# A change to a kernel

A Trainium2 kernel in raw Bass. Each change is traced through the code before it is run; then its result is given, and at the end why.

## The inputs

From the reference program:

~~~python
kernel_name = 'mk_decoder_preln_d1_seqx_r4_e6a87b'
~~~

The reference program's inputs, by name, type and shape:

~~~text
x: float32 [4, 512, 512]
ctx_2048: float32 [4, 512, 512]
L0_attn_Wk: float32 [512, 512]
L0_attn_Wv: float32 [512, 512]
L0_attn_Wr: float32 [512, 512]
L0_attn_Wo: float32 [512, 512]
L0_attn_tm_k: float32 [1, 1, 512]
L0_attn_tm_v: float32 [1, 1, 512]
L0_attn_tm_r: float32 [1, 1, 512]
L0_attn_time_decay: float32 [512]
L0_attn_time_first: float32 [512]
L0_attn_ln_g: float32 [512]
L0_attn_ln_b: float32 [512]
L0_xattn_w: float32 [512]
L0_xattn_u: float32 [512]
L0_ffn_gate_w: float32 [1408, 512]
L0_ffn_up_w: float32 [1408, 512]
L0_ffn_down_w: float32 [512, 1408]
L0_ffn_gate_s: float32 [1408]
L0_ffn_up_s: float32 [1408]
L0_ffn_down_s: float32 [512]
~~~

## The kernel

This version passes the check below. Parts that the changes do not touch are left out, as marked.

~~~python
from contextlib import ExitStack
import concourse.bass as bass
from concourse import mybir
F32 = mybir.dt.float32
F32R = mybir.dt.float32r
F32R_LOST = (1 << 12) - 1
I32 = mybir.dt.int32
AXIS_X = mybir.AxisListType.X
ALU = mybir.AluOpType
ACT = mybir.ActivationFunctionType
P = 128
EPS = 1e-5
LN2 = 0.6931471805599453
DEN_SHIFT = 31
EXP_SET = "natural_log_exp_and_others"
SILU_SET = "silu_and_others"
TM_K, TM_V, TM_R, DECAY, FIRST, LN_G, LN_B, XW, XU = range(9)
N_VEC = 9
def decoder_layer(nc, x, ctx_t, wk_t, wv_t, wr_t, wo_t, vecs_in, gate_t, up_t, down_t, ffn_scales, down_s, out):
    B, T, D = x.shape
    I = gate_t.shape[1]
    C = D // P
    TB = T // P
    NI = I // P
    HALF = T // 2
    HB = HALF // P
    NU = 2 * NI
    NB = 4
    uses = [(s, c) for s in ("turn1", "r") for c in range(C)]
    uses += [(s, c) for c in range(C) for s in ("k", "v")]
    uses += [(s, c) for s in ("turn2", "return2", "wo", "turn3", "y", "turn4") for c in range(C)]
    USES = len(uses)
    assert C == TB == NB and USES % NB == 0
    def use(s, c):
        return uses.index((s, c))
    ctx = ExitStack()
    with ctx:
        def sb(name, *shape, dt=F32):
            return ctx.enter_context(nc.sbuf_tensor("t_" + name, [P, *shape], dt))
        wk, wv, wr, wo = (sb(n, C, D) for n in ("wk", "wv", "wr", "wo"))
        gate, up = sb("gate", C, I, dt=F32R), sb("up", C, I, dt=F32R)
        down = sb("down", NI, D, dt=F32R)
# ... lines 43 to 45 left out
        ident = sb("ident", P)
# ... lines 47 to 53 left out
        xres = sb("xres", TB, D)
        xf = sb("xf", TB, D)
        z = sb("z", TB, D)
        zt = sb("zt", C, T + 1)
        mixk = sb("mixk", C, T)
        mixv = sb("mixv", C, T)
        tanh_r = sb("tanh_r", C, T)
        z4h, z4l = sb("z4h", C, T, dt=F32R), sb("z4l", C, T, dt=F32R)
        slot = sb("slot", 2, 4, T)
# ... lines 63 to 72 left out
        stats = sb("stats", TB, 6)
# ... lines 74 to 78 left out
        wkv = zt
        bank = [ctx.enter_context(nc.psum_tensor(f"bank{j}", [P, T], F32)) for j in range(NB)]
        gu = [ctx.enter_context(nc.psum_tensor(f"gu{j}", [P, 2, HALF], F32)) for j in range(2)]
        dacc = [ctx.enter_context(nc.psum_tensor(f"dacc{j}", [P, D], F32)) for j in range(HB)]
        per, head = {}, {}
        def sem(name, count, before=0):
            s = ctx.enter_context(nc.semaphore(name))
            per[s.name], head[s.name] = count, before
            return s
        x_in, ctx_in = sem("x_in", 16), sem("ctx_in", 16)
        filled = sem("filled", USES)
        stat_done, aggr_done = sem("stat_done", 4 * TB), sem("aggr_done", 4 * TB)
        veps_done, rstd_done = sem("veps_done", 4), sem("rstd_done", 4)
        nmr_done = sem("nmr_done", 1)
        z_done = sem("z_done", 3 * TB)
        zn_done = sem("zn_done", TB)
        zt_done = sem("zt_done", C)
        diff_done = sem("diff_done", C)
        mix_done = sem("mix_done", 3 * C)
        tanh_done = sem("tanh_done", C)
# ... lines 99 to 109 left out
        wkv_done = sem("wkv_done", 2 * C)
        lnt_done, rw_done = sem("lnt_done", C), sem("rw_done", C)
        x1_done, xf_done = sem("x1_done", TB), sem("xf_done", TB)
# ... lines 113 to 123 left out
        w_in = {n: sem(f"{n}_in", 0) for n in ("wr", "wk", "wv", "wo", "gate", "up", "down")}
        ident_done, const_done, pre_act, pre_dve = (
            sem("ident_done", 0), sem("const_done", 0), sem("pre_act", 0), sem("pre_dve", 0))
        def need(eng, s, b, k):
            v = b * per[s.name] + k + head[s.name]
            if isinstance(v, int) and v <= 0:
                return
            eng.wait_ge(s, v)
        def need_filled(eng, b, s, c):
            need(eng, filled, b, use(s, c) + 1)
        READ = {"turn1": zt_done, "r": tanh_done, "k": gap_done, "v": newv_done, "turn2": zn_done,
                "return2": lnt_done, "wo": x1_done, "turn3": ks_done, "y": xf_done, "turn4": z4l_done}
        def need_drained(eng, b, s, c):
            n = use(s, c)
            before, k = uses[n - NB]
            need(eng, READ[before], b if n >= NB else b - 1, k + 1)
        A_STEPS = ["stat1", "turn1", "mix_r", "project_r", "mix_kv", "kv0", "kv1", "front0"]
        for c in range(C):
            A_STEPS += [f"back{c}"] + [f"kv{c + 2}"] * (c + 2 < C) + [f"front{c + 1}"] * (c + 1 < C) + [f"fin{c}"]
        A_STEPS += ["turn2", "stat2", "return2", "rw", "wo", "x1", "stat3", "turn3", "xfront0"]
        for c in range(C):
            A_STEPS += [f"xback{c}"] + [f"xfront{c + 1}"] * (c + 1 < C) + [f"xfin{c}"]
        A_STEPS += ["y", "xf", "stat4", "turn4", "z4"]
        AHEAD = {"stat1": 2, "mix_r": 2, "back3": 2, "stat2": 2, "return2": 2, "stat3": 2,
                 "xback0": 2, "xfin0": 2, "xfin1": 2, "xfin2": 2, "xfin3": 2}
        def ffn_unit(u):
            steps = [f"up{v}" for v in range(2)] + ["silu0"] if u == 0 else []
            steps += [f"prod{u}"] + ([f"rest{u - 1}"] if u else []) + [f"high{u}"]
            steps += [f"silu{u + 1}"] if u + 1 < NU else []
            steps += [f"up{u + 2}"] if u + 2 < NU else []
            steps += [f"down{u - 1}"] if u else []
            if u == NI:
                steps += ["out0"]
            if u == NU - 1:
                steps += [f"rest{u}", f"down{u}", "out1"]
            return steps
        F_STEPS = [s for u in range(NU) for s in ffn_unit(u)]
        def overlapped():
            steps, u = [], 0
            for s in A_STEPS:
                for _ in range(AHEAD.get(s, 0)):
                    steps += ffn_unit(u)
                    u += 1
                steps.append(s)
            assert u == NU
            return steps
        ORDER_AF = overlapped()
        def run_first(step):
            for s in A_STEPS:
                step(s, 0, None)
                if s == "turn3":
                    step("weigh", 0, None)
                if s == "y":
                    step("flag", 0, None)
        def run_rest(eng, step):
            with eng.Fori(1, B) as b:
                for s in ORDER_AF:
                    step(s, b, b - 1)
            for s in F_STEPS:
                step(s, None, B - 1)
        def run(eng, step):
            run_first(step)
            run_rest(eng, step)
        block = ctx.enter_context(nc.Block())
        @block.sync
        def _(sp):
            sp.dma_start(vecs[:, :, :], vecs_in.rearrange("p (n c) -> p n c", c=C)).then_inc(vec_in, 16)
            def load_x(b):
                need(sp, xf_done, b, 0)
                src = x[b, :, :] if isinstance(b, int) else x[bass.ds(b, 1), :, :].rearrange("a t d -> (a t) d")
                sp.dma_start(xres[:, :, :], src.rearrange("(n p) d -> p n d", p=P)).then_inc(x_in, 16)
            def load_ctx(b):
                need_filled(sp, b, "v", C - 1)
                src = ctx_t[b, :, :] if isinstance(b, int) else ctx_t[bass.ds(b, 1), :, :].rearrange("a d t -> (a d) t")
                sp.dma_start(ctxt[:, :, :], src.rearrange("(c p) t -> p c t", p=P)).then_inc(ctx_in, 16)
            load_x(0)
            for name, tile, src in (("wr", wr, wr_t), ("wk", wk, wk_t), ("wv", wv, wv_t), ("wo", wo, wo_t)):
                sp.dma_start(tile[:, :, :], src.rearrange("(c p) e -> p c e", p=P)).then_inc(w_in[name], 16)
            sp.dma_start(fsc[:, :, :], ffn_scales.rearrange("p (n i) -> p n i", i=NI)).then_inc(stored[0], 16)
            sp.dma_start(dsb[:, :], down_s.to_broadcast([P, D])).then_inc(stored[1], 16)
            ffn_w = (("gate", gate, gate_t), ("up", up, up_t), ("down", down, down_t))
            raw = {n: nc.dram_tensor(f"{n}_words", src.shape, F32, kind="Internal").ap() for n, _, src in ffn_w}
            for name, _, src in ffn_w:
                sp.dma_start(raw[name], src).then_inc(raw_in[name], 16)
            for name, tile, _ in ffn_w:
                sp.wait_ge(raw_in[name], 16)
                sp.dma_start(tile[:, :, :].bitcast(F32), raw[name].rearrange("(c p) i -> p c i", p=P)).then_inc(w_in[name], 16)
            def step(s, b, f):
                if s == "stat1" and not (isinstance(b, int) and b == 0):
                    load_x(b)
                if s == "back3":
                    load_ctx(b)
                if s.startswith("out"):
                    for j in range(HB):
                        n = int(s[3:]) * HB + j
                        need(sp, o_done, f, n + 1)
                        dst = out[f, :, :] if isinstance(f, int) else out[bass.ds(f, 1), :, :].rearrange("a t d -> (a t) d")
                        sp.dma_start(dst[n * P:(n + 1) * P, :], otile[:, n % 2, :]).then_inc(stored[n % 2], 16)
            run(sp, step)
            for j in range(2):
                need(sp, stored[j], B, 0)
        @block.gpsimd
        def _(pool):
            pool.memset(ident[:, :], 0.0).then_inc(ident_done, 1)
            pool.wait_ge(ident_done, 1)
            pool.affine_select(out=ident[:, :], in_=ident[:, :], compare_op=ALU.not_equal, fill=1.0,
                               base=0, pattern=[[-1, P]], channel_multiplier=1).then_inc(ident_done, 1)
            pool.memset(mhalf[:, :], -0.5).then_inc(ident_done, 1)
            pool.wait_ge(ident_done, 3)
            def step(s, b, f):
                if s.startswith("stat"):
                    k = int(s[4:])
                    need(pool, veps_done, b, k)
                    pool.tensor_tensor(rstd[:, :], veps[:, :], mhalf[:, :], ALU.pow).then_inc(rstd_done, 1)
            run(pool, step)
        @block.tensor
        def _(pe):
            pe.wait_ge(ident_done, 2)
            def turn(b, s, tiles):
                for m in range(NB):
                    need_drained(pe, b, s, m)
                    for k in range(NB):
                        last = pe.transpose(bank[m][:, k * P:(k + 1) * P], tiles(m, k), ident[:, :])
                    last.then_inc(filled, 1)
            def project(b, s, w, c, src):
                need_drained(pe, b, s, c)
                for k in range(C):
                    last = pe.matmul(bank[use(s, c) % NB][:, :], w[:, k, c * P:(c + 1) * P], src[:, k, :],
                                     start=(k == 0), stop=(k == C - 1))
                last.then_inc(filled, 1)
            def down_unit(u, f, exact):
                hf, i = divmod(u, NI)
                need(pe, hh_done, f, u + 1)
                need(pe, hl_done, f, u + 1)
                if i == 0 and hf:
                    need(pe, oscaled, f, hf * HB)
                for j in range(HB):
                    for part in (hh, hl):
                        last = pe.matmul(dacc[j][:, :], as_read(part[:, u % 3, j * P:(j + 1) * P], exact),
                                         as_read(down[:, i, :], exact), start=(i == 0 and part is hh),
                                         stop=(i == NI - 1 and part is hl))
                last.then_inc(downed, 1)
            def as_read(ap, exact):
                return ap if exact else ap.bitcast(F32)
            def step(s, b, f):
                first = isinstance(b, int) and b == 0
                if s in ("turn1", "turn3", "turn4"):
                    need(pe, z_done, b, {"turn1": TB, "turn3": 2 * TB, "turn4": 3 * TB}[s])
                    turn(b, s, lambda m, k: z[:, k, m * P:(m + 1) * P])
                elif s == "project_r":
                    if first:
                        pe.wait_ge(w_in["wr"], 16)
                    need(pe, mix_done, b, C)
                    for c in range(C):
                        project(b, "r", wr, c, z)
                elif s.startswith("kv"):
                    c = int(s[2:])
                    if first and c == 0:
                        pe.wait_ge(w_in["wk"], 16)
                    if c == 0:
                        need(pe, mix_done, b, 2 * C)
                    project(b, "k", wk, c, mixk)
                    if first and c == 0:
                        pe.wait_ge(w_in["wv"], 16)
                    if c == 0:
                        need(pe, mix_done, b, 3 * C)
                    project(b, "v", wv, c, mixv)
                elif s == "turn2":
                    need(pe, wkv_done, b, C)
                    turn(b, s, lambda m, k: wkv[:, k, 1 + m * P:1 + (m + 1) * P])
                elif s == "return2":
                    need(pe, zn_done, b, TB)
                    turn(b, s, lambda m, k: z[:, k, m * P:(m + 1) * P])
                elif s == "wo":
                    if first:
                        pe.wait_ge(w_in["wo"], 16)
                    need(pe, rw_done, b, C)
                    for m in range(TB):
                        need_drained(pe, b, s, m)
                        for k in range(C):
                            last = pe.matmul(bank[m][:, :], mixk[:, k, m * P:(m + 1) * P], wo[:, k, :],
                                             start=(k == 0), stop=(k == C - 1))
                        last.then_inc(filled, 1)
                elif s == "y":
                    need(pe, wkv_done, b, 2 * C)
                    turn(b, s, lambda m, k: wkv[:, k, 1 + m * P:1 + (m + 1) * P])
                elif s == "flag":
                    pe.wait_ge(inexact_done, 1)
                    pe.matmul(gu[0][0:1, 0, 0:1], inexact[:, :], ones[:, :], start=True, stop=True).then_inc(summed, 1)
            def ffn_step(s, f, exact):
                if s.startswith("up"):
                    u = int(s[2:])
                    hf, i = divmod(u, NI)
                    if u == 0:
# ... lines 318 to 321 left out
                    for side, w in enumerate((gate, up)):
                        for k in range(C):
                            for part in (z4h, z4l):
                                last = pe.matmul(gu[u % 2][:, side, :], as_read(w[:, k, i * P:(i + 1) * P], exact),
                                                 as_read(part[:, k, hf * HALF:(hf + 1) * HALF], exact),
                                                 start=(k == 0 and part is z4h), stop=(k == C - 1 and part is z4l))
                    last.then_inc(gu_filled[u % 2], 1)
                elif s.startswith("down"):
                    down_unit(int(s[4:]), f, exact)
# ... lines 331 to 338 left out
        def _(act):
            loaded = []
            def table(name):
                if loaded[-1:] != [name]:
                    act.preload_act_table_set(name)
                    loaded.append(name)
# ... lines 345 to 348 left out
            act.activation(keep[:, :], keep[:, :], ACT.Exp).then_inc(pre_act, 1)
            act.activation(s_old[:, :], s_old[:, :], ACT.Exp, scale=-1.0).then_inc(pre_act, 1)
            act.wait_ge(stored[0], 16)
            def split_h(u, f):
                need(act, h_done, f, u + 1)
                if u >= 3:
                    need(act, downed, f, u - 2)
                act.activation(hh[:, u % 3, :], h[:, u % 3, :], ACT.Copy).then_inc(hh_done, 1)
            def step(s, b, f):
                if s == "stat1":
                    table(EXP_SET)
                elif s == "turn1":
                    for c in range(C):
                        need_filled(act, b, s, c)
                        act.activation(zt[:, c, 1:], bank[c][:, :], ACT.Copy).then_inc(zt_done, 1)
                elif s == "project_r":
                    table(SILU_SET)
                    for c in range(C):
                        need_filled(act, b, "r", c)
                        act.activation(tanh_r[:, c, :], bank[c][:, :], ACT.Tanh, scale=0.5).then_inc(tanh_done, 1)
                elif s.startswith("front"):
                    c = int(s[5:])
                    table(EXP_SET)
                    for m, sign in enumerate((-1.0, 1.0, 1.0, -1.0)):
                        need(act, arg_done, b, 4 * c + m + 1)
                        act.activation(slot[:, c % 2, m, :], slot[:, c % 2, m, :], ACT.Exp, scale=sign).then_inc(exp_done, 1)
                elif s.startswith("back"):
                    c = int(s[4:])
                    table(EXP_SET)
                    need(act, den_done, b, c + 1)
                    act.activation(slot[:, c % 2, 1, :], slot[:, c % 2, 0, :], ACT.Ln, scale=2.0 ** -DEN_SHIFT).then_inc(log_done, 1)
                    need(act, log_done, b, c + 1)
                    act.activation(slot[:, c % 2, 1, :], slot[:, c % 2, 1, :], ACT.Exp, scale=-1.0,
                                   bias=den_bias[:, :]).then_inc(rec_done, 1)
                elif s == "stat2":
                    need(act, nmr_done, b, 1)
                    for t in range(TB):
                        need_filled(act, b, "turn2", t)
                        act.activation(z[:, t, :], bank[t][:, :], ACT.Identity, scale=rstd[:, t:t + 1],
                                       bias=nmr[:, t:t + 1]).then_inc(zn_done, 1)
                elif s == "rw":
                    for c in range(C):
                        need_filled(act, b, "return2", c)
                        act.activation(mixk[:, c, :], bank[c][:, :], ACT.Identity, scale=half_g[:, c:c + 1],
                                       bias=half_b[:, c:c + 1]).then_inc(lnt_done, 1)
                elif s.startswith("xfront"):
                    c = int(s[6:])
                    table(EXP_SET)
                    need(act, ks_done, b, c + 1)
                    act.activation(slot[:, c % 2, 1, 1:], slot[:, c % 2, 0, 1:], ACT.Exp, bias=c_new[:, c:c + 1]).then_inc(xexp_done, 1)
                    act.activation(slot[:, c % 2, 3, :], slot[:, c % 2, 0, :], ACT.Exp).then_inc(xexp_done, 1)
                elif s.startswith("xback"):
                    c = int(s[5:])
                    table(EXP_SET)
                    need(act, den_done, b, C + c + 1)
                    act.activation(slot[:, c % 2, 1, :], slot[:, c % 2, 3, :], ACT.Ln).then_inc(log_done, 1)
                    need(act, log_done, b, C + c + 1)
                    act.activation(slot[:, c % 2, 1, :], slot[:, c % 2, 1, :], ACT.Exp, scale=-1.0).then_inc(rec_done, 1)
                elif s == "z4":
                    table(EXP_SET)
                    for c in range(C):
                        need_filled(act, b, "turn4", c)
                        act.activation(z4h[:, c, :], bank[c][:, :], ACT.Copy).then_inc(z4h_done, 1)
                elif s.startswith("silu"):
                    u = int(s[4:])
                    table(SILU_SET)
                    need(act, gu_filled[u % 2], f, u // 2 + 1)
                    act.activation(silu[:, u % 2, :], gu[u % 2][:, 0, :], ACT.Silu,
                                   scale=fsc[:, 0, u % NI:u % NI + 1]).then_inc(silu_done, 1)
                elif s.startswith("high"):
                    split_h(int(s[4:]), f)
            run(act, step)
        @block.vector
        def _(dve):
# ... lines 423 to 430 left out
            dve.wait_ge(const_done, 1)
            dve.tensor_tensor_scan(ramp[:, :], gap[:, :], gap[:, :], -1.0, ALU.add, ALU.mult).then_inc(const_done, 1)
            dve.wait_ge(vec_in, 16)
            dve.tensor_scalar(neg_wp[:, :], vecs[:, XW, :], 0.0, -1.0, ALU.max, ALU.mult).then_inc(const_done, 1)
            dve.tensor_scalar(keep[:, :], vecs[:, XW, :], 0.0, None, ALU.min).then_inc(const_done, 1)
            dve.wait_ge(const_done, 4)
            dve.tensor_tensor(bonus[:, :], vecs[:, XU, :], neg_wp[:, :], ALU.subtract).then_inc(const_done, 1)
            dve.wait_ge(const_done, 5)
            dve.tensor_scalar(ew[:, :], vecs[:, DECAY, :], 88.0, None, ALU.min)
            dve.tensor_scalar(c_new[:, :], bonus[:, :], 0.0, None, ALU.min)
            dve.tensor_scalar(half_g[:, :], vecs[:, LN_G, :], 0.5, None, ALU.mult)
            dve.tensor_scalar(half_b[:, :], vecs[:, LN_B, :], 0.5, None, ALU.mult)
            dve.tensor_scalar(s_old[:, :], bonus[:, :], 0.0, None, ALU.max).then_inc(pre_dve, 1)
            dve.wait_ge(pre_act, 3)
            dve.tensor_scalar(nw[:, :], ew[:, :], -1.0, None, ALU.mult).then_inc(const_done, 1)
            dve.wait_ge(const_done, 6)
            dve.wait_ge(stored[0], 16)
            dve.wait_ge(stored[1], 16)
            def normalise_stats(b, k, tile, ready):
                for t in range(TB):
                    ready(t)
                    dve.bn_stats(stats[:, t, :], tile(t)).then_inc(stat_done, 1)
                need(dve, stat_done, b, (k + 1) * TB)
                dve.memset(scrap[:, 0:1], 0.0)
                for t in range(TB):
                    dve.bn_aggr(mv[:, t, :], stats[:, t, :]).then_inc(aggr_done, 1)
                need(dve, aggr_done, b, (k + 1) * TB)
                dve.tensor_scalar(veps[:, :], mv[:, :, 1], EPS, None, ALU.add).then_inc(veps_done, 1)
                need(dve, rstd_done, b, k + 1)
            def normalise(b, k, src):
                for t in range(TB):
                    dve.tensor_scalar(z[:, t, :], src[:, t, :], mv[:, t, 0:1], rstd[:, t:t + 1],
                                      ALU.subtract, ALU.mult).then_inc(z_done, 1)
            def refine(b, c, r, num, den):
                sl = slot[:, c % 2]
                need(dve, rec_done, b, r + 1)
                dve.tensor_tensor(sl[:, den, :], sl[:, den, :], sl[:, 1, :], ALU.mult).then_inc(refine_done, 1)
                dve.tensor_tensor(sl[:, num, :], sl[:, num, :], sl[:, 1, :], ALU.mult).then_inc(refine_done, 1)
                need(dve, refine_done, b, 2 * r + 2)
                dve.scalar_tensor_tensor(out=wkv[:, c, 1:], in0=sl[:, den, :], scalar=2.0, in1=sl[:, num, :],
                                         op0=ALU.subtract, op1=ALU.mult, reverse0=True).then_inc(wkv_done, 1)
            def mix(b, tm, dst):
                for c in range(C):
                    need(dve, diff_done, b, c + 1)
                    dve.scalar_tensor_tensor(out=dst[:, c, :], in0=slot[:, 0, c, :], scalar=vecs[:, tm, c:c + 1],
                                             in1=zt[:, c, 0:T], op0=ALU.mult, op1=ALU.add).then_inc(mix_done, 1)
            def rest_h(u, f):
                need(dve, hh_done, f, u + 1)
                dve.tensor_tensor(hl[:, u % 3, :], h[:, u % 3, :], hh[:, u % 3, :].bitcast(F32),
                                  ALU.subtract).then_inc(hl_done, 1)
            def step(s, b, f):
                if s == "stat1":
                    need(dve, x_in, b, 16)
                    normalise_stats(b, 0, lambda t: xres[:, t, :], lambda t: None)
                    need_filled(dve, b - 1, "turn4", C - 1)
                    normalise(b, 0, xres)
                elif s == "mix_r":
                    for c in range(C):
                        need(dve, zt_done, b, c + 1)
                        dve.tensor_tensor(slot[:, 0, c, :], zt[:, c, 1:], zt[:, c, 0:T], ALU.subtract).then_inc(diff_done, 1)
                    mix(b, TM_R, z)
                elif s == "mix_kv":
                    mix(b, TM_K, mixk)
                    mix(b, TM_V, mixv)
                elif s.startswith("front"):
                    c = int(s[5:])
                    sl = slot[:, c % 2]
                    kb = bank[use("k", c) % NB]
                    need_filled(dve, b, "k", c)
                    dve.tensor_tensor_scan(pmax[:, 1:], nw[:, c:c + 1].to_broadcast([P, T]), kb[:, :], -1e38,
                                           ALU.add, ALU.max).then_inc(pmax_done, 1)
                    need(dve, pmax_done, b, c + 1)
                    dve.tensor_tensor(gap[:, :], pmax[:, 0:T], kb[:, :], ALU.subtract).then_inc(gap_done, 1)
                    need(dve, gap_done, b, c + 1)
                    first = vecs[:, FIRST, c:c + 1]
                    dve.tensor_scalar(sl[:, 0, :], gap[:, :], nw[:, c:c + 1], 0.0, ALU.add, ALU.max).then_inc(arg_done, 1)
                    dve.tensor_scalar(sl[:, 1, :], gap[:, :], ew[:, c:c + 1], None, ALU.min).then_inc(arg_done, 1)
                    dve.tensor_scalar(sl[:, 2, :], gap[:, :], first, 0.0, ALU.subtract, ALU.min).then_inc(arg_done, 1)
                    dve.tensor_scalar(sl[:, 3, :], gap[:, :], first, 0.0, ALU.subtract, ALU.max).then_inc(arg_done, 1)
                elif s.startswith("back"):
                    c = int(s[4:])
                    sl = slot[:, c % 2]
                    vb = bank[use("v", c) % NB]
                    need_filled(dve, b, "v", c)
                    need(dve, exp_done, b, 4 * c + 1)
                    dve.tensor_tensor(inp[:, :], sl[:, 0, :], vb[:, :], ALU.mult).then_inc(inp_done, 1)
                    need(dve, exp_done, b, 4 * c + 2)
                    dve.tensor_tensor_scan(den_st[:, 1:], sl[:, 1, :], sl[:, 0, :], 0.0, ALU.mult, ALU.add).then_inc(scan_done, 1)
                    need(dve, inp_done, b, c + 1)
                    dve.tensor_tensor_scan(num_st[:, 1:], sl[:, 1, :], inp[:, :], 0.0, ALU.mult, ALU.add).then_inc(scan_done, 1)
                    need(dve, exp_done, b, 4 * c + 4)
                    dve.tensor_tensor(gap[:, :], sl[:, 3, :], vb[:, :], ALU.mult).then_inc(newv_done, 1)
                    need(dve, scan_done, b, 2 * c + 2)
                    dve.tensor_tensor(sl[:, 0, :], sl[:, 2, :], den_st[:, 0:T], ALU.mult).then_inc(part_done, 1)
                    dve.tensor_tensor(sl[:, 2, :], sl[:, 2, :], num_st[:, 0:T], ALU.mult).then_inc(part_done, 1)
                    need(dve, part_done, b, 2 * c + 1)
                    dve.tensor_tensor(sl[:, 0, :], sl[:, 0, :], sl[:, 3, :], ALU.add).then_inc(den_done, 1)
                    need(dve, part_done, b, 2 * c + 2)
                    need(dve, newv_done, b, c + 1)
                    dve.tensor_tensor(sl[:, 2, :], sl[:, 2, :], gap[:, :], ALU.add).then_inc(num_done, 1)
                elif s.startswith("fin"):
                    c = int(s[3:])
                    need(dve, num_done, b, c + 1)
                    refine(b, c, c, 2, 0)
                elif s == "stat2":
                    normalise_stats(b, 1, lambda t: bank[t][:, :], lambda t: need_filled(dve, b, "turn2", t))
                    dve.scalar_tensor_tensor(out=nmr[:, :], in0=mv[:, :, 0], scalar=-1.0, in1=rstd[:, :],
                                             op0=ALU.mult, op1=ALU.mult).then_inc(nmr_done, 1)
                elif s == "rw":
                    for c in range(C):
                        need(dve, lnt_done, b, c + 1)
                        dve.scalar_tensor_tensor(out=mixk[:, c, :], in0=tanh_r[:, c, :], scalar=1.0, in1=mixk[:, c, :],
                                                 op0=ALU.add, op1=ALU.mult).then_inc(rw_done, 1)
                elif s == "x1":
                    for t in range(TB):
                        need_filled(dve, b, "wo", t)
                        dve.tensor_tensor(xres[:, t, :], bank[t][:, :], xres[:, t, :], ALU.add).then_inc(x1_done, 1)
                elif s == "stat3":
                    normalise_stats(b, 2, lambda t: xres[:, t, :], lambda t: need(dve, x1_done, b, t + 1))
                    normalise(b, 2, xres)
                elif s.startswith("xfront"):
                    c = int(s[6:])
                    need_filled(dve, b, "turn3", c)
                    dve.memset(slot[:, c % 2, 1, 0:1], 1.0).then_inc(one_done, 1)
                    dve.scalar_tensor_tensor(out=slot[:, c % 2, 0, :], in0=ramp[:, :], scalar=neg_wp[:, c:c + 1],
                                             in1=bank[c][:, :], op0=ALU.mult, op1=ALU.add).then_inc(ks_done, 1)
                elif s.startswith("xback"):
                    c = int(s[5:])
                    sl = slot[:, c % 2]
                    if c == 0:
                        need(dve, ctx_in, b, 16)
                    v = ctxt[:, c, :]
                    decay = keep[:, c:c + 1].to_broadcast([P, T])
                    need(dve, xexp_done, b, 2 * c + 2)
                    dve.tensor_tensor(inp[:, :], sl[:, 3, :], v, ALU.mult).then_inc(inp_done, 1)
                    dve.tensor_tensor_scan(den_st[:, 1:], decay, sl[:, 3, :], 0.0, ALU.mult, ALU.add).then_inc(scan_done, 1)
                    need(dve, inp_done, b, C + c + 1)
                    dve.tensor_tensor_scan(num_st[:, 1:], decay, inp[:, :], 0.0, ALU.mult, ALU.add).then_inc(scan_done, 1)
                    need(dve, one_done, b, c + 1)
                    dve.tensor_tensor(sl[:, 2, :], sl[:, 1, :], v, ALU.mult).then_inc(part_done, 1)
                    need(dve, scan_done, b, 2 * C + 2 * c + 2)
                    dve.scalar_tensor_tensor(out=sl[:, 3, :], in0=den_st[:, 0:T], scalar=s_old[:, c:c + 1],
                                             in1=sl[:, 1, :], op0=ALU.mult, op1=ALU.add).then_inc(den_done, 1)
                    need(dve, part_done, b, 2 * C + c + 1)
                    dve.scalar_tensor_tensor(out=sl[:, 2, :], in0=num_st[:, 0:T], scalar=s_old[:, c:c + 1],
                                             in1=sl[:, 2, :], op0=ALU.mult, op1=ALU.add).then_inc(num_done, 1)
                elif s.startswith("xfin"):
                    c = int(s[4:])
                    need(dve, num_done, b, C + c + 1)
                    refine(b, c, C + c, 2, 3)
                elif s == "xf":
                    if f is not None:
                        need(dve, o_done, f, TB)
                    for t in range(TB):
                        need_filled(dve, b, "y", t)
                        dve.tensor_tensor(xf[:, t, :], bank[t][:, :], xres[:, t, :], ALU.add).then_inc(xf_done, 1)
                elif s == "stat4":
                    normalise_stats(b, 3, lambda t: xf[:, t, :], lambda t: need(dve, xf_done, b, t + 1))
                    normalise(b, 3, xf)
                elif s == "z4":
                    for c in range(C):
                        need(dve, z4h_done, b, c + 1)
                        dve.tensor_tensor(z4l[:, c, :], bank[c][:, :], z4h[:, c, :].bitcast(F32),
                                          ALU.subtract).then_inc(z4l_done, 1)
                elif s.startswith("prod"):
                    u = int(s[4:])
                    need(dve, silu_done, f, u + 1)
                    if u >= 3:
# ... lines 599 to 604 left out
                elif s == "weigh":
                    n = 0
                    for name, tile in (("gate", gate), ("up", up), ("down", down)):
                        dve.wait_ge(w_in[name], 16)
                        words = tile[:, :, :].bitcast(I32).rearrange("p a b -> p (a b)")
                        for k in range(0, C * I, D):
# ... lines 611 to 626 left out
                elif s == "flag":
                    dve.wait_ge(summed, 1)
                    dve.tensor_scalar(general[0:1, :], gu[0][0:1, 0, 0:1], 0.0, None, ALU.is_gt).then_inc(general_done, 1)
                elif s.startswith("out"):
                    hf = int(s[3:])
                    need(dve, downed, f, (hf + 1) * NI)
                    for j in range(HB):
# ... lines 634 to 636 left out
                        need(dve, oscaled, f, n + 1)
                        dve.tensor_tensor(otile[:, n % 2, :], otile[:, n % 2, :], xf[:, n, :], ALU.add).then_inc(o_done, 1)
            run(dve, step)
def kernel(**inputs):
# ... lines 641 to 644 left out
    def columns(v):
        return _np.asarray(v).reshape(-1, P).T
    def turned(w):
        return _np.ascontiguousarray(_np.asarray(w).T)
# ... lines 649 to 666 left out
    args = [nc.dram_tensor("in_" + n, a.shape, _mybir.dt.from_np(a.dtype), kind="ExternalInput").ap() for n, a in arrays.items()]
    out = nc.dram_tensor("out", arrays["x"].shape, _mybir.dt.float32, kind="ExternalOutput").ap()
# ... lines 669 to 672 left out
~~~

## The check

Each version is built for the chip and then run in the instruction-level simulator with its race detector on. The run must end, and the outputs must be finite and agree with the reference within bounds. A version can fail by a data race, a semaphore race, a deadlock, NaN or inf, wrong values, a read of memory that it has not written, or a refusal by the build. The simulator fills memory that was never written with NaN and refuses most reads of bytes that still belong to an earlier tile. The race detector takes semaphore waits and drains, with what follows from them, as order. Queue order serves between TensorE's matmuls and transposes, except in the row-tile case below; on another engine it does not order a compute instruction's write after an earlier compute instruction's read, whatever the distance. It also counts as data races, when nothing orders them, two engines on one PSUM bank and 32-partition quadrant, reads included; two matmuls from different row tiles of one tiling mode into one bank and quadrant; and two Pool instructions in which different Q7 cores both read or both write the same 16 partitions, the cores being counted from each operand's start partition. A wait on an engine's compute instruction covers its earlier compute instructions. Most reads of SBUF or PSUM bytes last written under another tensor's name are refused, padding included.

## Change 1, to the kernel above

~~~diff
--- before.py
+++ after.py
@@ -26,9 +26,23 @@
     HB = HALF // P
     NU = 2 * NI
     NB = 4
-    uses = [(s, c) for s in ("turn1", "r") for c in range(C)]
-    uses += [(s, c) for c in range(C) for s in ("k", "v")]
-    uses += [(s, c) for s in ("turn2", "return2", "wo", "turn3", "y", "turn4") for c in range(C)]
+    A_STEPS = ["stat1", "turn1", "mix_k", "mix_v", "kv0", "mix_r", "kv1", "front0"]
+    for c in range(C):
+        A_STEPS += [f"back{c}"] + [f"kv{c + 2}"] * (c + 2 < C) + [f"r{2 * c - 4}", f"r{2 * c - 3}"] * (c + 2 >= C)
+        A_STEPS += [f"front{c + 1}"] * (c + 1 < C) + [f"part{c}", f"fin{c}"]
+    A_STEPS += ["turn2", "stat2", "return2", "rw", "wo"]
+    A_STEPS += [f"x1_{t}" for t in range(TB)] + ["stat3", "turn3", "xfront0"]
+    for c in range(C):
+        A_STEPS += [f"xback{c}"] + [f"xfront{c + 1}"] * (c + 1 < C) + [f"xpart{c}", f"xfin{c}"]
+    A_STEPS += ["y"] + [f"xf_{t}" for t in range(TB)] + ["stat4", "turn4", "z4"]
+    uses = []
+    for s in A_STEPS:
+        if s in ("turn1", "turn2", "return2", "wo", "turn3", "y", "turn4"):
+            uses += [(s, c) for c in range(C)]
+        elif s[:2] == "kv":
+            uses += [("k", int(s[2:])), ("v", int(s[2:]))]
+        elif s in [f"r{c}" for c in range(C)]:
+            uses.append(("r", int(s[1:])))
     USES = len(uses)
     assert C == TB == NB and USES % NB == 0
     def use(s, c):
@@ -137,15 +151,8 @@
             n = use(s, c)
             before, k = uses[n - NB]
             need(eng, READ[before], b if n >= NB else b - 1, k + 1)
-        A_STEPS = ["stat1", "turn1", "mix_r", "project_r", "mix_kv", "kv0", "kv1", "front0"]
-        for c in range(C):
-            A_STEPS += [f"back{c}"] + [f"kv{c + 2}"] * (c + 2 < C) + [f"front{c + 1}"] * (c + 1 < C) + [f"fin{c}"]
-        A_STEPS += ["turn2", "stat2", "return2", "rw", "wo", "x1", "stat3", "turn3", "xfront0"]
-        for c in range(C):
-            A_STEPS += [f"xback{c}"] + [f"xfront{c + 1}"] * (c + 1 < C) + [f"xfin{c}"]
-        A_STEPS += ["y", "xf", "stat4", "turn4", "z4"]
-        AHEAD = {"stat1": 2, "mix_r": 2, "back3": 2, "stat2": 2, "return2": 2, "stat3": 2,
-                 "xback0": 2, "xfin0": 2, "xfin1": 2, "xfin2": 2, "xfin3": 2}
+        AHEAD = {"stat1": 2, "back0": 1, "back1": 1, "back2": 1, "back3": 1, "turn2": 1, "stat2": 2, "return2": 2, "stat3": 3,
+                 "xback0": 1, "xfin0": 1, "xfin1": 2, "xfin2": 2, "xfin3": 2}
         def ffn_unit(u):
             steps = [f"up{v}" for v in range(2)] + ["silu0"] if u == 0 else []
             steps += [f"prod{u}"] + ([f"rest{u - 1}"] if u else []) + [f"high{u}"]
@@ -197,7 +204,7 @@
                 src = ctx_t[b, :, :] if isinstance(b, int) else ctx_t[bass.ds(b, 1), :, :].rearrange("a d t -> (a d) t")
                 sp.dma_start(ctxt[:, :, :], src.rearrange("(c p) t -> p c t", p=P)).then_inc(ctx_in, 16)
             load_x(0)
-            for name, tile, src in (("wr", wr, wr_t), ("wk", wk, wk_t), ("wv", wv, wv_t), ("wo", wo, wo_t)):
+            for name, tile, src in (("wk", wk, wk_t), ("wv", wv, wv_t), ("wr", wr, wr_t), ("wo", wo, wo_t)):
                 sp.dma_start(tile[:, :, :], src.rearrange("(c p) e -> p c e", p=P)).then_inc(w_in[name], 16)
             sp.dma_start(fsc[:, :, :], ffn_scales.rearrange("p (n i) -> p n i", i=NI)).then_inc(stored[0], 16)
             sp.dma_start(dsb[:, :], down_s.to_broadcast([P, D])).then_inc(stored[1], 16)
@@ -239,12 +246,16 @@
         @block.tensor
         def _(pe):
             pe.wait_ge(ident_done, 2)
-            def turn(b, s, tiles):
-                for m in range(NB):
-                    need_drained(pe, b, s, m)
-                    for k in range(NB):
-                        last = pe.transpose(bank[m][:, k * P:(k + 1) * P], tiles(m, k), ident[:, :])
-                    last.then_inc(filled, 1)
+            def turn(b, s, src, shift, made, before):
+                for k in range(NB):
+                    need(pe, made, b, before + k + 1)
+                    for m in range(NB):
+                        if k == 0:
+                            need_drained(pe, b, s, m)
+                        at = shift + m * P
+                        done = pe.transpose(bank[m][:, k * P:(k + 1) * P], src[:, k, at:at + P], ident[:, :])
+                        if k == NB - 1:
+                            done.then_inc(filled, 1)
             def project(b, s, w, c, src):
                 need_drained(pe, b, s, c)
                 for k in range(C):
@@ -268,32 +279,30 @@
             def step(s, b, f):
                 first = isinstance(b, int) and b == 0
                 if s in ("turn1", "turn3", "turn4"):
-                    need(pe, z_done, b, {"turn1": TB, "turn3": 2 * TB, "turn4": 3 * TB}[s])
-                    turn(b, s, lambda m, k: z[:, k, m * P:(m + 1) * P])
-                elif s == "project_r":
-                    if first:
-                        pe.wait_ge(w_in["wr"], 16)
-                    need(pe, mix_done, b, C)
-                    for c in range(C):
-                        project(b, "r", wr, c, z)
+                    turn(b, s, z, 0, z_done, {"turn1": 0, "turn3": TB, "turn4": 2 * TB}[s])
+                elif s.startswith("r") and s[1:].isdigit():
+                    c = int(s[1:])
+                    if c == 0:
+                        if first:
+                            pe.wait_ge(w_in["wr"], 16)
+                        need(pe, mix_done, b, 3 * C)
+                    project(b, "r", wr, c, z)
                 elif s.startswith("kv"):
                     c = int(s[2:])
                     if first and c == 0:
                         pe.wait_ge(w_in["wk"], 16)
                     if c == 0:
-                        need(pe, mix_done, b, 2 * C)
+                        need(pe, mix_done, b, C)
                     project(b, "k", wk, c, mixk)
                     if first and c == 0:
                         pe.wait_ge(w_in["wv"], 16)
                     if c == 0:
-                        need(pe, mix_done, b, 3 * C)
+                        need(pe, mix_done, b, 2 * C)
                     project(b, "v", wv, c, mixv)
                 elif s == "turn2":
-                    need(pe, wkv_done, b, C)
-                    turn(b, s, lambda m, k: wkv[:, k, 1 + m * P:1 + (m + 1) * P])
+                    turn(b, s, wkv, 1, wkv_done, 0)
                 elif s == "return2":
-                    need(pe, zn_done, b, TB)
-                    turn(b, s, lambda m, k: z[:, k, m * P:(m + 1) * P])
+                    turn(b, s, z, 0, zn_done, 0)
                 elif s == "wo":
                     if first:
                         pe.wait_ge(w_in["wo"], 16)
@@ -305,8 +314,7 @@
                                              start=(k == 0), stop=(k == C - 1))
                         last.then_inc(filled, 1)
                 elif s == "y":
-                    need(pe, wkv_done, b, 2 * C)
-                    turn(b, s, lambda m, k: wkv[:, k, 1 + m * P:1 + (m + 1) * P])
+                    turn(b, s, wkv, 1, wkv_done, C)
                 elif s == "flag":
                     pe.wait_ge(inexact_done, 1)
                     pe.matmul(gu[0][0:1, 0, 0:1], inexact[:, :], ones[:, :], start=True, stop=True).then_inc(summed, 1)
@@ -361,18 +369,18 @@
                     for c in range(C):
                         need_filled(act, b, s, c)
                         act.activation(zt[:, c, 1:], bank[c][:, :], ACT.Copy).then_inc(zt_done, 1)
-                elif s == "project_r":
+                elif s.startswith("r") and s[1:].isdigit():
+                    c = int(s[1:])
                     table(SILU_SET)
-                    for c in range(C):
-                        need_filled(act, b, "r", c)
-                        act.activation(tanh_r[:, c, :], bank[c][:, :], ACT.Tanh, scale=0.5).then_inc(tanh_done, 1)
+                    need_filled(act, b, "r", c)
+                    act.activation(tanh_r[:, c, :], bank[use("r", c) % NB][:, :], ACT.Tanh, scale=0.5).then_inc(tanh_done, 1)
                 elif s.startswith("front"):
                     c = int(s[5:])
                     table(EXP_SET)
                     for m, sign in enumerate((-1.0, 1.0, 1.0, -1.0)):
                         need(act, arg_done, b, 4 * c + m + 1)
                         act.activation(slot[:, c % 2, m, :], slot[:, c % 2, m, :], ACT.Exp, scale=sign).then_inc(exp_done, 1)
-                elif s.startswith("back"):
+                elif s.startswith("part"):
                     c = int(s[4:])
                     table(EXP_SET)
                     need(act, den_done, b, c + 1)
@@ -397,7 +405,7 @@
                     need(act, ks_done, b, c + 1)
                     act.activation(slot[:, c % 2, 1, 1:], slot[:, c % 2, 0, 1:], ACT.Exp, bias=c_new[:, c:c + 1]).then_inc(xexp_done, 1)
                     act.activation(slot[:, c % 2, 3, :], slot[:, c % 2, 0, :], ACT.Exp).then_inc(xexp_done, 1)
-                elif s.startswith("xback"):
+                elif s.startswith("xpart"):
                     c = int(s[5:])
                     table(EXP_SET)
                     need(act, den_done, b, C + c + 1)
@@ -446,10 +454,9 @@
             dve.wait_ge(const_done, 6)
             dve.wait_ge(stored[0], 16)
             dve.wait_ge(stored[1], 16)
-            def normalise_stats(b, k, tile, ready):
-                for t in range(TB):
-                    ready(t)
-                    dve.bn_stats(stats[:, t, :], tile(t)).then_inc(stat_done, 1)
+            def token_stats(t, tile):
+                dve.bn_stats(stats[:, t, :], tile).then_inc(stat_done, 1)
+            def finish_stats(b, k):
                 need(dve, stat_done, b, (k + 1) * TB)
                 dve.memset(scrap[:, 0:1], 0.0)
                 for t in range(TB):
@@ -481,17 +488,20 @@
             def step(s, b, f):
                 if s == "stat1":
                     need(dve, x_in, b, 16)
-                    normalise_stats(b, 0, lambda t: xres[:, t, :], lambda t: None)
+                    for t in range(TB):
+                        token_stats(t, xres[:, t, :])
+                    finish_stats(b, 0)
                     need_filled(dve, b - 1, "turn4", C - 1)
                     normalise(b, 0, xres)
-                elif s == "mix_r":
+                elif s == "mix_k":
                     for c in range(C):
                         need(dve, zt_done, b, c + 1)
                         dve.tensor_tensor(slot[:, 0, c, :], zt[:, c, 1:], zt[:, c, 0:T], ALU.subtract).then_inc(diff_done, 1)
+                    mix(b, TM_K, mixk)
+                elif s == "mix_v":
+                    mix(b, TM_V, mixv)
+                elif s == "mix_r":
                     mix(b, TM_R, z)
-                elif s == "mix_kv":
-                    mix(b, TM_K, mixk)
-                    mix(b, TM_V, mixv)
                 elif s.startswith("front"):
                     c = int(s[5:])
                     sl = slot[:, c % 2]
@@ -520,6 +530,9 @@
                     dve.tensor_tensor_scan(num_st[:, 1:], sl[:, 1, :], inp[:, :], 0.0, ALU.mult, ALU.add).then_inc(scan_done, 1)
                     need(dve, exp_done, b, 4 * c + 4)
                     dve.tensor_tensor(gap[:, :], sl[:, 3, :], vb[:, :], ALU.mult).then_inc(newv_done, 1)
+                elif s.startswith("part"):
+                    c = int(s[4:])
+                    sl = slot[:, c % 2]
                     need(dve, scan_done, b, 2 * c + 2)
                     dve.tensor_tensor(sl[:, 0, :], sl[:, 2, :], den_st[:, 0:T], ALU.mult).then_inc(part_done, 1)
                     dve.tensor_tensor(sl[:, 2, :], sl[:, 2, :], num_st[:, 0:T], ALU.mult).then_inc(part_done, 1)
@@ -533,7 +546,10 @@
                     need(dve, num_done, b, c + 1)
                     refine(b, c, c, 2, 0)
                 elif s == "stat2":
-                    normalise_stats(b, 1, lambda t: bank[t][:, :], lambda t: need_filled(dve, b, "turn2", t))
+                    for t in range(TB):
+                        need_filled(dve, b, "turn2", t)
+                        token_stats(t, bank[t][:, :])
+                    finish_stats(b, 1)
                     dve.scalar_tensor_tensor(out=nmr[:, :], in0=mv[:, :, 0], scalar=-1.0, in1=rstd[:, :],
                                              op0=ALU.mult, op1=ALU.mult).then_inc(nmr_done, 1)
                 elif s == "rw":
@@ -541,12 +557,14 @@
                         need(dve, lnt_done, b, c + 1)
                         dve.scalar_tensor_tensor(out=mixk[:, c, :], in0=tanh_r[:, c, :], scalar=1.0, in1=mixk[:, c, :],
                                                  op0=ALU.add, op1=ALU.mult).then_inc(rw_done, 1)
-                elif s == "x1":
-                    for t in range(TB):
-                        need_filled(dve, b, "wo", t)
-                        dve.tensor_tensor(xres[:, t, :], bank[t][:, :], xres[:, t, :], ALU.add).then_inc(x1_done, 1)
+                elif s.startswith("x1_"):
+                    t = int(s[3:])
+                    need_filled(dve, b, "wo", t)
+                    dve.tensor_tensor(xres[:, t, :], bank[t][:, :], xres[:, t, :], ALU.add).then_inc(x1_done, 1)
+                    need(dve, x1_done, b, t + 1)
+                    token_stats(t, xres[:, t, :])
                 elif s == "stat3":
-                    normalise_stats(b, 2, lambda t: xres[:, t, :], lambda t: need(dve, x1_done, b, t + 1))
+                    finish_stats(b, 2)
                     normalise(b, 2, xres)
                 elif s.startswith("xfront"):
                     c = int(s[6:])
@@ -568,6 +586,9 @@
                     dve.tensor_tensor_scan(num_st[:, 1:], decay, inp[:, :], 0.0, ALU.mult, ALU.add).then_inc(scan_done, 1)
                     need(dve, one_done, b, c + 1)
                     dve.tensor_tensor(sl[:, 2, :], sl[:, 1, :], v, ALU.mult).then_inc(part_done, 1)
+                elif s.startswith("xpart"):
+                    c = int(s[5:])
+                    sl = slot[:, c % 2]
                     need(dve, scan_done, b, 2 * C + 2 * c + 2)
                     dve.scalar_tensor_tensor(out=sl[:, 3, :], in0=den_st[:, 0:T], scalar=s_old[:, c:c + 1],
                                              in1=sl[:, 1, :], op0=ALU.mult, op1=ALU.add).then_inc(den_done, 1)
@@ -578,14 +599,16 @@
                     c = int(s[4:])
                     need(dve, num_done, b, C + c + 1)
                     refine(b, c, C + c, 2, 3)
-                elif s == "xf":
-                    if f is not None:
+                elif s.startswith("xf_"):
+                    t = int(s[3:])
+                    if t == 0 and f is not None:
                         need(dve, o_done, f, TB)
-                    for t in range(TB):
-                        need_filled(dve, b, "y", t)
-                        dve.tensor_tensor(xf[:, t, :], bank[t][:, :], xres[:, t, :], ALU.add).then_inc(xf_done, 1)
+                    need_filled(dve, b, "y", t)
+                    dve.tensor_tensor(xf[:, t, :], bank[t][:, :], xres[:, t, :], ALU.add).then_inc(xf_done, 1)
+                    need(dve, xf_done, b, t + 1)
+                    token_stats(t, xf[:, t, :])
                 elif s == "stat4":
-                    normalise_stats(b, 3, lambda t: xf[:, t, :], lambda t: need(dve, xf_done, b, t + 1))
+                    finish_stats(b, 3)
                     normalise(b, 3, xf)
                 elif s == "z4":
                     for c in range(C):
~~~

### Trace

1. The diff, hunk by hunk.
 - `A_STEPS` and `uses` are rebuilt near the top, and `uses` follows PE step order. This sets the indices of banks 0 to 3 and of `filled`.
 - The old `A_STEPS` is removed and `AHEAD` redistributed.
 - The weight load order changes: wk, wv, wr, wo.
 - `turn` goes k-outer and waits per k on `z_done`, `wkv_done` or `zn_done`.
 - `project_r` becomes `r0..r3`, and the `mix_done` thresholds change.
 - ACT: tanh runs per step; `back` and `xback` work moves to `part` and `xpart`.
 - DVE: stats split into `token_stats` and `finish_stats`, mixes reordered to k, v, r. `back` splits into `back`/`part`, `xback` into `xback`/`xpart`, and `x1` and `xf` go per token.

2. Step list with C = 4: stat1, turn1, mix_k, mix_v, kv0, mix_r, kv1, front0. Then back0, kv2, front1, part0, fin0. Then back1, kv3, front2, part1, fin1. Then back2, r0, r1, front3, part2, fin2. Then back3, r2, r3, part3, fin3. At c = 2, `2*c-4` = 0; at c = 3 it is 2.
 Uses: turn1 0–3, k0 4, v0 5, k1 6, v1 7, k2 8, v2 9, k3 10, v3 11, r0–r3 12–15, turn2 16–19, return2 20–23, wo 24–27, turn3 28–31, y 32–35, turn4 36–39. USES = 40, divisible by 4. `AHEAD` sums to 2+4+1+2+2+3+1+1+6 = 22. The old table gave 11 × 2 = 22, so `assert u == NU` holds as before.

3. Can a bank be refilled too early? r0 (bank 0) follows k2 and waits `gap_done` 3, the last read of that bank in front2. r1 (bank 1) follows v2 and waits `newv_done` 3. r2 waits `gap_done` 4 from front3 and r3 `newv_done` 4 from back3. turn2 on bank m waits `tanh_done` m+1. ACT reads `bank[use("r", c) % NB]`, which is bank c. Each wait names the last reader, so no bank is shared by two engines at once.

4. `turn` with k outermost: at k = 0 all four banks are drained, and `filled` rises only at k = 3, once per bank in order. For return2 at k = 0, m = 3, the wait is `zn_done` 4, which ACT reaches from turn2's fills and `nmr_done` 1, neither of which waits for return2. That makes no cycle. In turn3 the wait is `z_done` TB+k+1 and in y `wkv_done` C+k+1, both counting the tile about to be read. The Trainium skill's PSUM page says `first_mm` clears bits and not data; nothing accumulates here, so interleaving banks is harmless.

5. The mixes. mix_k gives `mix_done` 4, mix_v 8, mix_r 12. PE waits C, 2C and 3C for k, v and r. mix_r writes `z` after mix_k has waited `zt_done` 4, which follows turn1's last transpose. `slot[:, 0]` holds the differences until mix_r; front0 overwrites it only after its own `pmax_done` and `gap_done` waits, which cover mix_r.

6. Could the three engines wait in a circle? ACT order is front0, front1, part0, front2, part1, r0, r1, front3, part2, r2, r3, part3. DVE order is front0, back0, front1, part0, fin0 and so on. ACT part0 needs `den_done` 1 from DVE part0, which waits on `scan_done` 2, already issued. DVE fin0 needs `rec_done` 1 from ACT part0. ACT r0 needs PE r0, which waits for front2 and the mixes. ACT front3 follows r1, which needs `newv_done` 3 from back2, and back2 uses exps of front2. The queue moves.

7. Buffers live across the new back/part cut. part0 reads `sl[:, 2]`, `sl[:, 3]`, `den_st`, `num_st` and `gap`. front1 stands between back0 and part0. It writes `pmax`, `gap` and the other slot, number 1. `den_st` and `num_st` are next written in back1, after fin0. Is `gap` still the product?
 back0 ends with `dve.tensor_tensor(gap[:, :], sl[:, 3, :], vb[:, :], ALU.mult).then_inc(newv_done, 1)`.
 front1 then runs `dve.tensor_tensor(gap[:, :], pmax[:, 0:T], kb[:, :], ALU.subtract).then_inc(gap_done, 1)`.
 part0 runs `need(dve, newv_done, b, c + 1)` and adds `gap` into `sl[:, 2, :]`. `newv_done` is 1 since back0, so the wait passes. `gap` now holds pmax − k of channel block 1. Nothing printed restores it.

8. Is this a race rather than a wrong value? front1 waits `pmax_done` 2 before its `gap` write, covering back0's write. It then waits `gap_done` 2 before going on, so part0's read is ordered after the overwrite. Every order is fixed, and the data is stale by design. The same happens at c = 1 and c = 2. At c = 3 there is no front4, so block 3 keeps its product.

9. What values arrive? The scan seed is `-1e38`, and `pmax[:, 0:T]` shifts by one, so column 0 is the maximum before the first token. The memset of that column is in lines left out. The scan's own seed makes −1e38 the matching value. With it, `gap` column 0 is about −1e38. In the passing code that was clamped by `ALU.min`/`ALU.max` and went through Exp, giving 0 or 1. Now it is added raw to the numerator.
 For token 0, den is about exp(0) = 1 and the reciprocal about 1, so `wkv` in blocks 0 to 2 is about −1e38 in 384 of 512 channels. turn2 carries this to `bn_stats` in stat2. The sum, 384 × 1e38 = 3.8e40, and the variance near 1e75 both exceed fp32's 3.4e38. Infinity appears; `nmr` = −mean × rstd can become inf × 0 = NaN. If the hidden column were some small number, the result would be finite and wrong instead.

10. The cross part: xfront c+1 between xback c and xpart c writes slot (c+1)%2 entries 0 and 1 only. xpart c reads `den_st`, `num_st` and slot c%2, and `gap` takes no part. xpart's inputs survive.

11. Stats: x1_t waits `x1_done` t+1 before `bn_stats`, and `stats` was released by the `aggr_done` wait in stat2. `finish_stats` waits `stat_done` (k+1)·4. For `xf_0` the wait `o_done` stands before the first write to `xf`; out1 comes before xfin3 and out0 before stat3, so it is reachable. SP still meets "stat1" and "back3". Step names do not collide: `xf_0` matches neither `xfront` nor `xfin`, and `rest` fails `isdigit`.

12. Weighing. Races, cycles and illegal operands were not found. The overwritten `gap` is certain on every schedule, in the first batch already. The likely first symptom is an overflow from the −1e38 column in stat2, so non-finite numbers; the rival is finite wrong values if the unseen column is mild or the overflow is squashed by rstd = 0.

Verdict before the run: it produces NaN or inf (chance of passing: 3 in 100).

### Result

The version produced NaN or inf.

~~~text
NonfiniteError: t_stats has 2 nonfinite elements, 0.26041666666666663%
~~~

## Trying a fix

Step 7 found it: `front1` overwrites `gap` before `part0` adds it. The message fits one token's write to `t_stats`: 2 of 128 × 6 elements is its 0.2604%, likely the two variance fields of token 0. The repair needs a product buffer that survives the next front; `inp` does.

~~~diff
--- before.py
+++ after.py
@@ -530,5 +530,6 @@
                     dve.tensor_tensor_scan(num_st[:, 1:], sl[:, 1, :], inp[:, :], 0.0, ALU.mult, ALU.add).then_inc(scan_done, 1)
                     need(dve, exp_done, b, 4 * c + 4)
-                    dve.tensor_tensor(gap[:, :], sl[:, 3, :], vb[:, :], ALU.mult).then_inc(newv_done, 1)
+                    need(dve, scan_done, b, 2 * c + 2)
+                    dve.tensor_tensor(inp[:, :], sl[:, 3, :], vb[:, :], ALU.mult).then_inc(newv_done, 1)
                 elif s.startswith("part"):
                     c = int(s[4:])
@@ -541,5 +542,5 @@
                     need(dve, part_done, b, 2 * c + 2)
                     need(dve, newv_done, b, c + 1)
-                    dve.tensor_tensor(sl[:, 2, :], sl[:, 2, :], gap[:, :], ALU.add).then_inc(num_done, 1)
+                    dve.tensor_tensor(sl[:, 2, :], sl[:, 2, :], inp[:, :], ALU.add).then_inc(num_done, 1)
                 elif s.startswith("fin"):
                     c = int(s[3:])
~~~

The added `scan_done` wait ends the numerator scan's read of `inp` before the product replaces it. `front` never writes `inp`, and the next `back` or `xback` writes it only after a `num_done` wait. No count or space changes, and `newv_done` still marks the last read of the value bank. The remaining risk is a second fault of the new step order, hidden so far, or one in left-out lines. Chance of passing: 88 in 100.

The patched version passed the check.

The run confirms that `inp` cures the fault in the simulator; the patched version was not run on a chip. `inp` is a sufficient buffer, though the text before the patch says "needs": consuming `gap` in time would do too. The 128 × 6 elements are one `bn_stats` write for a tile of 128 tokens, not the write of one token; two bad elements fit one token within that tile. The token 0 reading rests on the left-out setup of `pmax` column 0. The cross half never uses `gap`.

## Why change 1 failed

The rule comes from the code: a semaphore counts a write and does not protect the bytes afterwards. `need(dve, newv_done, b, c + 1)` therefore passes although the product is gone. Before the change, the addition into `sl[:, 2, :]` stood inside the `back` step, so no `front` could come between the write of `gap` and its read. A chip would compute the same wrong numerator (not run).

The trace in hindsight. Step 7 decided it, and step 8 rightly made it an ordered overwrite and no race. Step 10 is false: "writes slot (c+1)%2 entries 0 and 1 only". ACT's `xfront` also writes entry 3, with `slot[:, c % 2, 3, :]`; it is still the other slot, so the conclusion stands, and the patched version passes with the cross order unchanged. Step 9 rests on a left-out memset for column 0. The first message supports its variance but does not confirm the overflowing sum that it names beside it. The result settles the doubt in step 12 between non-finite and finite wrong values.

To carry over. When a step is cut in two and another step is placed between the halves, list every scratch buffer that the second half reads and check that the inserted step does not write it. A wait on the old writer's semaphore still passes after an overwrite.
